# A change to a kernel

A Trainium2 kernel in Tile. Each change is traced through the code before it is run; then its result is given, and at the end why.

## The inputs

The reference program's inputs, by name, type and shape:

~~~text
x: float32 [4, 64, 64, 128]
L0_conv_in_proj_w: float32 [512, 128]
L0_conv_conv_w: float32 [256, 1, 3, 3]
L0_conv_conv_b: float32 [256]
L0_conv_x_proj_weight: float32 [4, 40, 256]
L0_conv_dt_projs_weight: float32 [4, 256, 8]
L0_conv_dt_projs_bias: float32 [4, 256]
L0_conv_A_logs: float32 [1024, 16]
L0_conv_Ds: float32 [1024]
L0_conv_out_norm_w: float32 [256]
L0_conv_out_norm_b: float32 [256]
L0_conv_out_proj_w: float32 [128, 256]
L1_conv_w1: float32 [128, 128, 16, 2]
L1_conv_w2: float32 [128, 128, 16, 2]
L1_conv_ff_w0: float32 [128, 512]
L1_conv_ff_b0: float32 [512]
L1_conv_ff_w1: float32 [512, 128]
L1_conv_ff_b1: float32 [128]
L1_conv_ln_g: float32 [128]
L1_conv_ln_b: float32 [128]
L2_conv_key_w: float32 [1, 16, 16, 9, 2]
L2_conv_key_skip_w: float32 [1, 16]
L2_conv_key_skip_b: float32 [16]
L2_conv_query_w: float32 [1, 16, 16, 9, 2]
L2_conv_query_skip_w: float32 [1, 16]
L2_conv_query_skip_b: float32 [16]
L2_conv_value_w: float32 [1, 16, 16, 9, 2]
L2_conv_value_skip_w: float32 [1, 16]
L2_conv_value_skip_b: float32 [16]
L2_conv_proj_w: float32 [16, 1, 32, 17, 2]
L2_conv_proj_skip_w: float32 [16, 1]
L2_conv_proj_skip_b: float32 [1]
L2_conv_norm1_g: float32 [1]
L2_conv_norm1_b: float32 [1]
L2_conv_attn_norm_g: float32 [1]
L2_conv_attn_norm_b: float32 [1]
L2_conv_norm2_g: float32 [1]
L2_conv_norm2_b: float32 [1]
L2_conv_mixer_w1: float32 [1, 1, 32, 17, 2]
L2_conv_mixer_skip_w1: float32 [1, 1]
L2_conv_mixer_skip_b1: float32 [1]
L2_conv_mixer_norm_g1: float32 [1]
L2_conv_mixer_norm_b1: float32 [1]
L2_conv_mixer_w2: float32 [1, 1, 32, 17, 2]
L2_conv_mixer_skip_w2: float32 [1, 1]
L2_conv_mixer_skip_b2: float32 [1]
L2_conv_mixer_norm_g2: float32 [1]
L2_conv_mixer_norm_b2: float32 [1]
L2_conv_mixer_out_g: float32 [1]
L2_conv_mixer_out_b: float32 [1]
L3_conv_qkv_w: float32 [384, 128]
L3_conv_qkv_b: float32 [384]
L3_conv_rpb: float32 [4, 13, 13]
L3_conv_proj_w: float32 [128, 128]
L3_conv_proj_b: float32 [128]
~~~

## The kernel

This version passes the check below. Parts that the changes do not touch are left out, as marked.

~~~python
from contextlib import ExitStack
from copy import copy
import numpy as np
import concourse.bass as bass
import concourse.tile as tile
from concourse import mybir
from concourse.masks import make_identity
F32 = mybir.dt.float32
AF = mybir.ActivationFunctionType
ALU = mybir.AluOpType
AX = mybir.AxisListType
PSUM = bass.MemoryType.PSUM
P = 128
Q = 68
NB = 4
NT = 4096
DM = 128
NJ = NT // P
CH = 512
NCH = NT // CH
K4 = 4
NS = 16
class Shared:
    def __init__(self, tc, pool, A):
        nc = tc.nc
        self.nc, self.tc = nc, tc
        self.ident = pool.tile([P, P], F32, name="ident")
        make_identity(nc, self.ident)
        self.gmat = pool.tile([P, P], F32, name="gmat")
        nc.sync.dma_start(self.gmat, A["c_gmat"])
        self.eps5 = pool.tile([P, 1], F32, name="eps5")
        nc.vector.memset(self.eps5, 1e-5)
    def rstd(self, pool, var, shape, tag):
        r = pool.tile(shape, F32, name=tag)
        self.nc.scalar.activation(r, var, AF.Sqrt, bias=self.eps5[: shape[0]])
        self.nc.vector.reciprocal(r, r)
        return r
    def group_norm(self, src, psum, small, keep=None, tag="gt"):
        nc = self.nc
        st = small.tile([P, NCH, 6], F32, name="gn_st")
        for c in range(NCH):
            ps = psum.tile([P, CH], F32, name="gn_ps", tag=tag)
            for q in range(4):
                nc.tensor.transpose(ps[:, q * P : (q + 1) * P], src(4 * c + q), self.ident)
            nc.vector.bn_stats(st[:, c, :], ps)
            if keep is not None:
                nc.scalar.copy(keep[:, c * CH : (c + 1) * CH], ps)
        return self.group_scale(st, psum, small, tag)
    def group_scale(self, st, psum, small, tag):
        nc = self.nc
        mv = small.tile([P, 2], F32, name="gn_mv")
        nc.vector.bn_aggr(mv, st)
        gm = psum.tile([P, 1], F32, name="gn_gm", tag=tag)
        nc.tensor.matmul(gm, lhsT=self.gmat, rhs=mv[:, 0:1], start=True, stop=True)
        gms = small.tile([P, 1], F32, name="gn_gms")
        nc.vector.tensor_copy(gms, gm)
        d = small.tile([P, 1], F32, name="gn_d")
        nc.vector.tensor_tensor(d, mv[:, 0:1], gms, ALU.subtract)
        nc.vector.scalar_tensor_tensor(d, d, d, mv[:, 1:2], ALU.mult, ALU.add)
        gv = psum.tile([P, 1], F32, name="gn_gv", tag=tag)
        nc.tensor.matmul(gv, lhsT=self.gmat, rhs=d, start=True, stop=True)
        s = self.rstd(small, gv, [P, 1], "gn_s")
        o = small.tile([P, 1], F32, name="gn_o")
        nc.vector.scalar_tensor_tensor(o, gms, -1.0, s, ALU.mult, ALU.mult)
        return s, o
def layer0(sh, A, x_in, x_out, scr):
    tc, nc = sh.tc, sh.nc
    with ExitStack() as ctx:
        pool = lambda name, bufs, **kw: ctx.enter_context(tc.tile_pool(name=name, bufs=bufs, **kw))
        wp = pool("l0w", 1)
        tmp = pool("l0tmp", 2)
        small = pool("l0small", 2)
        ps = pool("l0ps", 1, space=PSUM)
        psx = pool("l0psx", 3, space=PSUM)
        psm = pool("l0psm", 1, space=PSUM)
        psy = pool("l0psy", 1, space=PSUM)
        w_in = wp.tile([P, 4, P], F32, name="w_in")
        nc.sync.dma_start(w_in, A["in_proj"].rearrange("i (m d) -> i m d", d=P))
        cols = wp.tile([P, 32], F32, name="cols")
# ... lines 80 to 84 left out
        conv_nb = wp.tile([P, 2], F32, name="conv_nb")
        nc.vector.tensor_scalar(conv_nb, conv_b, -1.0, None, ALU.mult)
        w_x = wp.tile([P, 2, K4, 40], F32, name="w_x")
        nc.sync.dma_start(w_x, A["x_proj"].rearrange("(s p) k c -> p s k c", p=P))
        w_dt = wp.tile([65, K4, 2 * P], F32, name="w_dt")
# ... lines 90 to 92 left out
        xds = [wp.tile([65, CH], F32, name=f"xd{n}") for n in range(2)]
        for xd in xds:
# ... lines 95 to 97 left out
        w_out = wp.tile([P, 2, P], F32, name="w_out")
        nc.sync.dma_start(w_out, A["out_proj"].rearrange("(s p) o -> p s o", p=P))
        sel = wp.tile([40, 4, P], F32, name="sel")
        nc.sync.dma_start(sel, A["c_sel"])
        diag = wp.tile([P, 2, 32], F32, name="diag")
        nc.sync.dma_start(diag, A["c_diag"])
        A_neg = wp.tile([P, K4, 2, NS], F32, name="A_neg")
# ... lines 105 to 107 left out
        D_sum = wp.tile([P, 2], F32, name="D_sum")
        nc.vector.tensor_reduce(D_sum, Ds.rearrange("p k s -> p s k"), AX.X, ALU.add)
        D_diag = wp.tile([P, 2, P], F32, name="D_diag")
        for s in range(2):
            nc.vector.tensor_scalar(D_diag[:, s, :], sh.ident, D_sum[:, s : s + 1], None, ALU.mult)
        taps = wp.tile([P, 2, 9, P], F32, name="taps")
# ... lines 114 to 117 left out
        def before(b, bank, later):
            st = small.tile([P, NCH, 6], F32, name="gn_st")
            for c in range(NCH):
                yield "f"
                t = tmp.tile([P, 4, DM], F32, name="xs", tag="t2", bufs=4)
# ... lines 123 to 131 left out
            for c in range(NCH):
                yield "f"
                r0, r1 = max(8 * c - 1, 0), min(8 * c + 9, 64)
                j0, j1 = r0 // 2, (r1 + 1) // 2
                t = tmp.tile([P, 6, DM], F32, name="xt", bufs=1)
                nc.sync.dma_start(t[:, 0 : j1 - j0], tiles(x_in(b)[j0 * P : j1 * P, :]))
                pad = tmp.tile([P, 2, 10, 66], F32, name="pad")
# ... lines 139 to 144 left out
                xn = tmp.tile([P, 6 * P], F32, name="xn", bufs=1)
# ... lines 146 to 174 left out
                for s in range(2):
                    yield "z"
                    zp = bank("zp")
                    nc.tensor.matmul(zp, lhsT=w_in[:, 2 + s, :], rhs=xn[:, o : o + CH], start=True, stop=True)
                    silu(zp, 0.0, 0.0, scr(f"z{b % 3}")[s, :, c * CH : (c + 1) * CH], later, (0, 0, 1))
                    for t in range(9):
                        if t % 3 == 0:
                            yield "c"
# ... lines 183 to 195 left out
        def silu(v, bias, minus, dst, later, wait):
            e = tmp.tile([P, CH], F32, name="e", tag="t2", bufs=4)
            def product():
                nc.vector.scalar_tensor_tensor(e, v, bias, e, ALU.add, ALU.mult)
                nc.sync.dma_start(dst, e)
            later("act0", nc.scalar.activation, e, v, AF.Exp, scale=-1.0, bias=minus)
            later("act1", nc.scalar.activation, e, e, AF.Ln, bias=1.0, slots=1 + wait[0])
            later("act0" if wait[1] else "act2", nc.scalar.activation, e, e, AF.Exp, scale=-1.0, slots=1 + wait[1])
            later("dve", product, slots=1 + wait[2])
            return e
        def by_columns(xo, dst, c):
            xw = tmp.tile([P, 64, 8], F32, name="xw", tag="t2", bufs=4)
            nc.scalar.copy(xw, xo.rearrange("p (h w) -> p w h", w=64))
            nc.sync.dma_start(dst.rearrange("p (w h) -> p w h", h=64)[:, :, 8 * c : 8 * c + 8], xw)
        def after(b, st, later):
            mv = small.tile([P, NJ, 2], F32, name="ln_mv")
# ... lines 212 to 217 left out
            for c in range(NCH):
                yield "f"
                rows = slice(c * CH, (c + 1) * CH)
                y = tmp.tile([P, 4, 2 * P], F32, name="yf", tag="t4", bufs=4)
                nc.sync.dma_start(y, tiles(scr(f"y2{b % 2}")[rows, :]))
                z = tmp.tile([P, 2, CH], F32, name="zf", tag="t4", bufs=4)
# ... lines 224 to 231 left out
                yg = tmp.tile([P, 2, CH], F32, name="yg", bufs=1)
                for s in range(2):
                    yield "x"
                    pt = psx.tile([P, CH], F32, name="pg", tag="x")
                    for q in range(4):
                        nc.tensor.transpose(pt[:, q * P : (q + 1) * P], y[:, q, s * P : (s + 1) * P], sh.ident)
                    norm = dict(scale=on_w[:, s : s + 1], bias=on_b[:, s : s + 1])
                    later("act0", nc.scalar.activation, yg[:, s, :], pt, AF.Identity, **norm)
                yield "f"
                xr = tmp.tile([P, 4, DM], F32, name="xr", tag="t2", bufs=4)
                nc.sync.dma_start(xr, tiles(x_in(b)[rows, :]))
                nc.gpsimd.tensor_tensor(yg, yg, z, ALU.mult)
                yield "x"
                op = psx.tile([P, CH], F32, name="op", tag="x").rearrange("p (q d) -> p q d", q=4)
# ... lines 246 to 251 left out
        def residual(b, rows, xr, op):
            nc.vector.tensor_tensor(xr, xr, op, ALU.add)
            nc.sync.dma_start(tiles(x_out(b)[rows, :]), xr)
        def fetch(b, k, c):
            u = tmp.tile([P, 2, CH], F32, name="u")
            pc = NCH - 1 - c if k >= 2 else c
            nc.sync.dma_start(
                u, scr(f"xw{b % 2}" if k % 2 else f"xr{b % 2}")[:, :, pc * CH : (pc + 1) * CH].rearrange("s p t -> p s t")
            )
            return u, (u[:, :, ::-1] if k >= 2 else u)
        def inputs(k, c, u):
            xd_ps = spare("xd_ps")[0:40, :]
            for s in range(2):
                nc.tensor.matmul(xd_ps, lhsT=w_x[:, s, k, :], rhs=u[:, s, :], start=(s == 0), stop=(s == 1))
            yield
            xd = xds[c % 2]
            nc.scalar.copy(xd[0:40, :], xd_ps)
            bd = scr(f"B{(NCH * k + c) % 3}")
            nc.sync.dma_start(bd, xd[8:24, :])
            yield xd, bd
            delta = tmp.tile([P, 2, CH], F32, name="delta")
            for s in range(2):
                dp = spare("dp")
                nc.tensor.matmul(dp, lhsT=w_dt[:, k, s * P : (s + 1) * P], rhs=xd, start=True, stop=True)
                yield
                nc.scalar.activation(delta[:, s, :], dp, AF.Exp)
                nc.scalar.activation(delta[:, s, :], delta[:, s, :], AF.Ln, bias=1.0)
                yield
                nc.vector.scalar_tensor_tensor(delta[:, s, :], delta[:, s, :], 88.0, dp, ALU.min, ALU.max)
                yield
            du = tmp.tile([P, 2, CH], F32, name="du")
            nc.gpsimd.tensor_tensor(du, delta, u, ALU.mult)
            yield delta, du
        def broadcast(bd, g):
            Bb = tmp.tile([P, 4, CH], F32, name="Bb", bufs=3)
            nc.sync.dma_start(Bb, bd[4 * g : 4 * g + 4, :].partition_broadcast(P))
            return Bb
        spare = lambda name: psm.tile([P, CH], F32, name=name, tag="m")
        ring = [0]
        def any_bank(name):
            ring[0] += 1
            return spare(name) if ring[0] % 4 == 0 else psx.tile([P, CH], F32, name=name, tag="x")
        for _ in before(0, any_bank, lambda place, f, *a, slots=1, **kw: f(*a, **kw)):
            pass
        units = [(b, k, c) for b in range(NB) for k in (1, 3, 0, 2) for c in range(NCH)]
        per = len(units) // NB
        u, v = fetch(*units[0])
        coming = inputs(*units[0][1:], v)
        next(coming)
        xd, bd = next(coming)
        Bb = broadcast(bd, 0)
        for ready in coming:
            pass
        LAG = 7
        queue = []
        copied = None
        def transposed():
            nonlocal copied
            todo, copied = copied, None
            pt = None
            if queue:
                G = queue[0]
                q = G["q"]
                G["q"] += 1
                pt = ps.tile([P, 4, 2, P], F32, name="pt")
                for j in range(4):
                    t0 = q * P + j * 32
                    for s in range(2):
                        nc.tensor.transpose(
                            pt[:, j, s, :], G["h"][:, s, t0 : t0 + 32, :].rearrange("p t n -> p (t n)"), sh.ident
                        )
                if q == 3:
                    queue.pop(0)
            if todo is not None:
                products(*todo)
            if pt is not None:
                hT = tmp.tile([P, 4, 2 * P], F32, name="hT")
                copied = G, q, hT
                return lambda: nc.scalar.copy(hT, pt.rearrange("p j s d -> p j (s d)"))
            return lambda: None
        def products(G, q, hT):
            U = G["unit"]
# ... lines 334 to 336 left out
            if U["yT"][e] is None:
                U["yT"][e] = psy.tile([P, 2, 2 * P], F32, name=f"yT{e}")
# ... lines 339 to 375 left out
        sides = []
        ends = {}
        taken = 0
        CRS = {3: 0, 4: 1, 10: 2, 11: 3}
        BUSY = (*CRS, 5, 6, 7, 8, 9)
        todo = {}
        slot = 0
        def later(place, f, *a, slots=1, **kw):
            todo.setdefault((slot + slots, place), []).append(lambda: f(*a, **kw))
        def flush(place, at=None):
            for f in todo.pop((slot if at is None else at, place), ()):
                f()
        def flush_all():
            for at in range(slot, slot + 6):
                for place in ("dve", "act0", "act1", "act2"):
                    flush(place, at)
        def weights(Ws, g, rev, cr):
            W = Ws[g] = tmp.tile([P, 16, 32], F32, name="W", bufs=4)
            nc.vector.tensor_tensor(
                W,
                cr.rearrange("p (a t) -> p a t", t=32),
                diag[:, rev : rev + 1, :].to_broadcast([P, 16, 32]),
                ALU.mult,
            )
        with tc.manual_schedule(engines=order):
            for i, (b, k, c) in enumerate(units):
                if i % per == 0:
                    ln_st = small.tile([P, NJ, 1, 6], F32, name="ln_st")
                    if b + 1 < NB:
                        sides.append(Side(before(b + 1, spare, later), 17 + 8 * 15, NS * i, 29 * NS))
                rev = k >= 2
                pc = NCH - 1 - c if rev else c
                dst = lambda n, pc=pc, b=b: tiles(scr(f"y2{b % 2}" if n == 2 else f"y{n}")[pc * CH : (pc + 1) * CH, :])
                delta, du = ready
                if c == 0:
                    state = small.tile([P, 2, NS], F32, name="state")
# ... lines 412 to 415 left out
                for n in range(NS):
                    slot = NS * i + n
                    g, q = divmod(n, 4)
                    if q == 0:
# ... lines 420 to 424 left out
                        h = tmp.tile([P, 2, CH, 4], F32, name="h", bufs=3)
                        G = dict(unit=unit, g=g, h=h, q=0)
                    dB = tmp.tile([P, 2, CH], F32, name="dB", bufs=3)
                    nc.gpsimd.tensor_tensor(dB, du, B_now[:, q : q + 1, :].to_broadcast([P, 2, CH]), ALU.mult)
                    flush("dve")
                    if i + 1 < len(units) and n in (8, 10):
                        next(coming)
                    for s in range(2):
                        dA = psx.tile([P, CH], F32, name="dA", tag="x")
# ... lines 434 to 437 left out
                        if s == 0 and i + 1 < len(units):
                            if n == 6:
                                xd_next, bd_next = next(coming)
                            if n in (7, 9):
                                next(coming)
                        flush(f"act{s}")
                    copy = transposed() if slot >= LAG else (lambda: None)
# ... lines 445 to 449 left out
                    if n in CRS:
                        cr = spare("cr")
                        nc.tensor.matmul(cr, lhsT=sel[:, CRS[n], :], rhs=xd[0:40, :], start=True, stop=True)
                        later("dve", weights, Ws, CRS[n], int(rev), cr)
# ... lines 454 to 463 left out
                    if i + 1 < len(units):
                        if n == 1:
                            u_next, v_next = fetch(*units[i + 1])
                        if n == 5:
                            coming = inputs(*units[i + 1][1:], v_next)
                        if n in (5, 6, 8):
                            next(coming)
                        if n == 12:
                            ready = next(coming)
                    if n == 10:
                        y = unit["y"] = tmp.tile([P, 4, 2 * P], F32, name="y", tag="t4", bufs=4)
# ... lines 475 to 478 left out
                        elif k != 1:
                            nc.sync.dma_start(y, dst(1 if k == 3 else 0))
                    inside = any(d.inside for d in sides)
                    free = n not in BUSY and not inside and slot >= taken
                    for d in sides:
                        if d.need == "c":
                            ok = n == 14 or d.inside
                        else:
                            at = dict(f=True, x=n in (4, 6, 8, 10), m=free, z=free and n == 12)
                            ok = d.due(slot) and at[d.need]
                        if ok:
                            taken = slot + {"z": 2, "c": 3}.get(d.need, taken - slot)
                            d.step()
                            break
                    sides = [d for d in sides if d.need]
                if i + 1 < len(units):
                    u, xd, bd = u_next, xd_next, bd_next
# ... lines 496 to 504 left out
class Side:
    def __init__(self, pieces, count, first, slots):
        self.pieces, self.count, self.first, self.slots = pieces, count, first, slots
        self.done, self.run = 0, 0
        self.need = next(pieces)
    @property
    def inside(self):
        return self.need == "c" and self.run % 3 > 0
    def due(self, slot):
        return slot >= self.first and self.done * self.slots <= (slot - self.first) * self.count
    def step(self):
        self.done += 1
        self.run = self.run + 1 if self.need == "c" else 0
        self.need = next(self.pieces, None)
    def finish(self, flush):
        while self.need:
            flush()
            self.step()
        flush()
def layer1_weights(sh, A, wp):
    nc = sh.nc
    w = {}
    for name in ("w1", "w2"):
        w[name] = wp.tile([P, 16, 2, P], F32, name=name)
        nc.sync.dma_start(w[name], A[name])
    w["ff0"] = wp.tile([P, 4, P], F32, name="ff0")
    nc.scalar.dma_start(w["ff0"], A["ff_w0"].rearrange("i (f k) -> i f k", k=P))
    w["ff1"] = wp.tile([P, 4, P], F32, name="ff1")
    nc.scalar.dma_start(w["ff1"], A["ff_w1"].rearrange("(f k) o -> k f o", k=P))
    w["b0"] = wp.tile([P, 4], F32, name="b0")
    nc.scalar.dma_start(w["b0"], A["ff_b0"])
    w["rows"] = wp.tile([P, 3, P], F32, name="rows1")
    nc.scalar.dma_start(w["rows"], A["l1_rows"].partition_broadcast(P))
    w["an"] = wp.tile([P, 96], F32, name="c_an1")
    nc.scalar.dma_start(w["an"], A["c_an1"])
    w["sy"] = wp.tile([P, 256], F32, name="c_sy1")
    nc.scalar.dma_start(w["sy"], A["c_sy1"])
    return w
def layer1_image(sh, w, pools, x_dram, x_out):
    nc = sh.nc
    big, tmp, small, ps = pools
    x = big.tile([P, NJ, DM], F32, name="x1")
    load_image(nc, x, x_dram)
    s_, o_ = sh.group_norm(lambda j: x[:, j, :], ps, small, tag="a")
    o8 = small.tile([P, 1], F32, name="o8")
    nc.vector.tensor_scalar(o8, o_, 8.0, None, ALU.mult)
    hT = big.tile([P, NT], F32, name="hT", bufs=1)
    for axis in range(2):
        if axis == 0:
            xa = x
        else:
            xa = big.tile([P, NJ, DM], F32, name="xa", bufs=1)
# ... lines 557 to 559 left out
        U = tmp.tile([P, 64, 3, 16], F32, name="U1", bufs=1)
        for g in range(NJ // 4):
            pu = ps.tile([P, 4 * 96], F32, name="pu", tag="a")
# ... lines 563 to 568 left out
        G = tmp.tile([P, 64, 16, 2], F32, name="G1", bufs=1)
        wm = w["w1"] if axis == 0 else w["w2"]
        for g in range(4):
            pg = ps.tile([P, 4, 2, 64], F32, name="pg", tag="b")
# ... lines 573 to 581 left out
        for g in range(4):
            pt = ps.tile([P, 4, P], F32, name="pt", tag="a")
# ... lines 584 to 586 left out
            GT = tmp.tile([P, 4, P], F32, name="GT1")
            nc.scalar.copy(GT, pt)
            for q in range(0, 4, 2):
                ph = ps.tile([P, 8, 64], F32, name="ph", tag="b")
# ... lines 591 to 605 left out
    for c in range(NCH):
        h1 = tmp.tile([P, 4, CH], F32, name="h1")
        for f in range(4):
            pf = ps.tile([P, CH], F32, name="pf", tag="a")
            nc.tensor.matmul(pf, lhsT=w["ff0"][:, f, :], rhs=hT[:, c * CH : (c + 1) * CH], start=True, stop=True)
            nc.scalar.activation(h1[:, f, :], pf, AF.Relu, bias=w["b0"][:, f : f + 1])
        po = ps.tile([P, 4, DM], F32, name="po", tag="b")
# ... lines 613 to 618 left out
        h2 = tmp.tile([P, 4, DM], F32, name="h2")
        nc.vector.tensor_tensor(h2, po, row(0), ALU.add)
        st = small.tile([P, 4, 6], F32, name="ln_st")
        mv = small.tile([P, 4, 2], F32, name="ln_mv")
# ... lines 623 to 635 left out
def load_image(nc, x, x_dram):
    for q in range(4):
        nc.sync.dma_start(
            x[:, 8 * q : 8 * q + 8, :], x_dram[1024 * q : 1024 * q + 1024, :].rearrange("(j p) d -> p j d", p=P)
        )
def layer1(sh, A, x_in, x_out):
    tc, nc = sh.tc, sh.nc
    with ExitStack() as ctx:
        pool = lambda name, bufs, **kw: ctx.enter_context(tc.tile_pool(name=name, bufs=bufs, **kw))
        wp = pool("l1w", 1)
        pools = pool("l1big", 2), pool("l1tmp", 2), pool("l1small", 2), pool("l1ps", 4, space=PSUM)
        w = layer1_weights(sh, A, wp)
        for b in range(NB):
            layer1_image(sh, w, pools, x_in(b), x_out(b))
def layer2_weights(sh, A, wp, setup, ps, wt):
    nc = sh.nc
    w = {}
    def load(name, shape, src, pool=wp, eng=nc.sync):
        w[name] = pool.tile(shape, F32, name=name)
        eng.dma_start(w[name], src)
        return w[name]
# ... lines 657 to 666 left out
    for name, n0, n1 in (("wqk", 0, 1), ("wvp", 2, 4)):
        w[name] = wp.tile([P, 8], F32, name=name)
# ... lines 669 to 672 left out
    w["i_fan"] = wp.tile([64, 2, 64], F32, name="i_fan")
    for a in range(2):
        nc.vector.tensor_copy(w["i_fan"][:, a, :], sh.ident[:64, :64])
    w["i_sum"] = wp.tile([P, 64], F32, name="i_sum")
    nc.vector.tensor_tensor(w["i_sum"], sh.ident[:, 0:64], sh.ident[:, 64:128], ALU.add)
    w["ones"] = wp.tile([P, P], F32, name="ones")
    nc.vector.memset(w["ones"], 1.0)
    w["tokM"] = wp.tile([P, P], F32, name="tokM")
# ... lines 681 to 684 left out
    def three(name):
        return load(name, [Q, 32, 16], A[name], setup, nc.scalar)
# ... lines 687 to 691 left out
    W = setup.tile([Q, 32, 16], F32, name="Wpv")
# ... lines 693 to 701 left out
    W2 = setup.tile([Q, 32, 2, 8], F32, name="Wpv2")
    nc.vector.tensor_copy(W2, W.rearrange("p r (h e) -> p r e h", e=2))
    for g in range(4):
        pw = ps.tile([P, Q], F32, name="pw", tag="a")
        nc.tensor.transpose(pw, W2[:, 8 * g : 8 * g + 8].rearrange("p r e h -> p (r e h)"), sh.ident[:Q, :Q])
        wr = setup.tile([P, Q], F32, name="wr", bufs=2)
        nc.vector.tensor_copy(wr, pw)
        nc.sync.dma_start(wt[8 * g : 8 * g + 8].rearrange("r e (h m) -> (r e h) m", m=Q), wr)
    t = setup.tile([1, 16], F32, name="dc_t")
    nc.vector.tensor_tensor(t, pa[0:1, 0, :], rows[0:1, 4], ALU.add)
    nc.vector.tensor_tensor(t, t, rows[0:1, 3], ALU.mult)
    w["dc"] = wp.tile([1, 1], F32, name="dc")
# ... lines 714 to 730 left out
    ):
        w[name] = wp.tile([P, 3, 16], F32, name=name)
        tt(w[name], a0, b0, ALU.mult)
        t = setup.tile([P, 3, 16], F32, name="qk_t")
# ... lines 735 to 738 left out
    w["Wb"] = wp.tile([P, 16], F32, name="Wb")
# ... lines 740 to 743 left out
    def __init__(self, nc):
        self.nc, self.free, self.t, self.first = nc, {}, 0.0, None
# ... lines 746 to 757 left out
        self.free[name] = end
        self.first = self.first or name
        self.t = end + land
    def __getattr__(self, name):
        engine = getattr(self.nc, name)
        class Engine:
            def __getattr__(_, op):
                f = getattr(engine, op)
                def call(*args, **kw):
                    r = f(*args, **kw)
                    self.spend(name, op, args[0] if args else kw["out"])
                    return r
                return call
        return Engine()
# ... lines 772 to 787 left out
def layer2_image(sh, w, pools, x_in, x_out, scr, wt, parity):
    nc = sh.nc
    big, tmp, small, ps = pools
    T = [P, NJ, DM]
# ... lines 792 to 795 left out
    own = lambda shape, name, pool=small: pool.tile(shape, F32, name=f"{name}_{parity}")
    col = lambda name: own([P, NJ], name)
    large = lambda name, shape=T: big.tile(shape, F32, name=name, tag="big", bufs=7)
    held = lambda shape, name: ps.tile(shape, F32, name=name, tag=f"held{parity}", bufs=1)
# ... lines 800 to 819 left out
    def norm_scale(var, n, name):
        sc = col(name)
        nc.scalar.activation(sc, var, AF.Sqrt, bias=sh.eps5)
        yield True
        nc.vector.reciprocal(sc, sc)
        ts(sc, sc, scal(n), None, ALU.mult)
        return sc
    def minus_mean(mu, sc, name):
        sf = col(name)
        stt(sf, mu, -1.0, sc, ALU.mult, ALU.mult)
        return sf
    def affine(out, src, sc, sf, c):
        for j in range(8 * c, 8 * c + 8):
            if sf is None:
                nc.scalar.activation(out[:, j, :], src[:, j, :], AF.Copy, scale=sc[:, j : j + 1])
            else:
                nc.scalar.activation(
                    out[:, j, :], src[:, j, :], AF.Identity, scale=sc[:, j : j + 1], bias=sf[:, j : j + 1]
                )
    def dft_y(src):
        U = large("U2", [P, 64, 2, 32])
        for g in range(NJ // 4):
            pu = ps.tile([P, 4, P], F32, name="pu", tag="a")
            for q in range(4):
                nc.tensor.matmul(pu[:, q, :], lhsT=src[:, 4 * g + q, :], rhs=w["an"], start=True, stop=True)
            nc.scalar.copy(U[:, 8 * g : 8 * g + 8].rearrange("p t q r -> p (t q r)"), pu.rearrange("p q m -> p (q m)"))
            yield g == 7
        return U
    def synthesis(Z, put):
        def columns(g0):
            S = tmp.tile([P, 4, 2, P], F32, name="S2", bufs=3)
            for e in range(0, 4, 2):
                pa = ps.tile([P, 2, 256], F32, name="pa", tag="a")
# ... lines 853 to 863 left out
        S = columns(0)
        yield False
        for g0 in range(0, 16, 4):
            S_next = columns(g0 + 4) if g0 < 12 else None
            for u in range(2):
                pb = ps.tile([P, 4, DM], F32, name="pb", tag="b")
# ... lines 870 to 878 left out
            S = S_next
            yield g0 == 12
    def at(t, u, g0):
        return t.rearrange("p (g u) c -> p u g c", u=2)[:, u, g0 : g0 + 4, :]
    xg = large("xg")
# ... lines 884 to 886 left out
    for c in range(NCH):
        pg = ps.tile([P, CH], F32, name="pg", tag="a")
# ... lines 889 to 894 left out
    pso = ps.tile([P, 2, DM], F32, name="pso", tag="a")
# ... lines 896 to 924 left out
    pc = ps.tile([P, 66], F32, name="pc", tag="a")
# ... lines 926 to 940 left out
    U = yield from dft_y(xg)
    Xs = own([P, 32, Q], "Xs", tmp)
    for g in range(8):
        px = ps.tile([64, 4, Q], F32, name="px", tag="b")
# ... lines 945 to 956 left out
    XG = w["XG"][parity]
# ... lines 958 to 968 left out
    for v, r0, r1 in ((1, 0, 8), (2, 8, 9), (0, 9, 16), (3, 16, 17), (0, 17, 24), (1, 24, 32), (None, 0, 0)):
        nr = r1 - r0
        if nr:
            V = tmp.tile([66, 64, 8], F32, name="V2", tag="S2", bufs=3)
            pv = ps.tile([66, 64, nr], F32, name="pv", tag="a")
# ... lines 974 to 983 left out
    pT = ps.tile([P, 5, 64], F32, name="pT", tag="a")
    for n in range(5):
        nc.tensor.transpose(pT[:, n, :], XG[:, n, :], sh.ident[:64, :64])
    TT = own([P, 5, 64], "TT")
    nc.vector.tensor_copy(TT, pT)
    G = own([64, 64], "G2")
    stt(G, pG, scT[:64], sc_row[:64], ALU.mult, ALU.mult)
    yield True
    Z = large("Z2", [P, 4, 16, 64])
    H = [P, 16, 64]
# ... lines 994 to 1004 left out
    SH = [P, 8, 64]
    S = own(SH, "Sc", tmp)
    pG2 = ps.tile([P, 64], F32, name="pG2", tag="a")
# ... lines 1008 to 1010 left out
    psc = ps.tile(SH, F32, name="psc", tag="b")
# ... lines 1012 to 1034 left out
    PT = own([P, 4, 2, 64], "PT", tmp)
    pp = ps.tile([P, 4, P], F32, name="pp", tag="b")
# ... lines 1037 to 1051 left out
    pbt = ps.tile([P, 64], F32, name="pbt", tag="a")
    nc.tensor.matmul(pbt, lhsT=Pb.rearrange("p u s -> p (u s)"), rhs=w["i_sum"], start=True, stop=True)
    BD = w["BD"][parity]
    for u in range(2):
        nc.vector.tensor_copy(BD[64 * u : 64 * u + 64, 64 * u : 64 * u + 64], pbt[64 * u : 64 * u + 64, :])
    BI = own([P, P], "BI")
    stt(BI, BD, scT, sh.ident, ALU.mult, ALU.add)
    yield True
    pbs = ps.tile([P, 1], F32, name="pbs", tag="a")
# ... lines 1061 to 1064 left out
    for c in range(NCH):
        part = slice(c * CH, (c + 1) * CH)
        pk = ps.tile([P, CH], F32, name="pk", tag="b")
# ... lines 1068 to 1077 left out
    for g in range(4):
        pz = ps.tile([Q, 8, 64], F32, name="pz", tag="b")
        for e in range(8):
            r = 8 * g + e
            wr = tmp.tile([P, 8, Q], F32, name="wr2", bufs=3)
# ... lines 1083 to 1086 left out
            WX = tmp.tile([P, 8, Q], F32, name="WX", bufs=3)
# ... lines 1088 to 1115 left out
    def spectral(src, mix):
        U = yield from dft_y(src)
        Zm = own([Q, 64, 32], "Zp", tmp)
        for g in range(4):
            px = ps.tile([Q, 16, 32], F32, name="pq", tag="b")
# ... lines 1121 to 1177 left out
def layer2(sh, A, x_in, x_out, scr, wt):
    tc, nc = sh.tc, sh.nc
    with ExitStack() as ctx:
        pool = lambda name, bufs, **kw: ctx.enter_context(tc.tile_pool(name=name, bufs=bufs, **kw))
        wp = pool("l2w", 1)
        ps = pool("l2ps", 3, space=PSUM)
        with tc.tile_pool(name="l2set", bufs=1) as setup:
            w = layer2_weights(sh, A, wp, setup, ps, wt)
        for name, shape in (("XG", [64, 5, P]), ("BD", [P, P])):
            w[name] = [wp.tile(shape, F32, name=f"{name}{n}") for n in range(2)]
# ... lines 1188 to 1195 left out
        free = [0, 1]
        def image(b):
            n = free.pop(0)
            yield from layer2_image(paced, w, pools, x_in(b), x_out(b), (scr(n), scr(2 + n)), wt, n)
            free.append(n)
        with tc.manual_schedule(engines=engines):
            paced.nc.in_turn((image(b) for b in range(NB)), 2)
def layer3(sh, A, x_in, out, v_pads):
    tc, nc = sh.tc, sh.nc
    tt = nc.vector.tensor_tensor
    with ExitStack() as ctx:
        pool = lambda name, bufs, **kw: ctx.enter_context(tc.tile_pool(name=name, bufs=bufs, **kw))
        wp = pool("l3w", 1)
# ... lines 1209 to 1216 left out
        ):
            w[name] = wp.tile(shape, F32, name=name)
            nc.sync.dma_start(w[name], src)
        scale = 32**-0.5
        qb = wp.tile([P, 1], F32, name="qb")
        nc.vector.tensor_scalar(qb, w["qkv_b"][:, 0:1], scale, None, ALU.mult)
        kps = [wp.tile([P, 70, 70], F32, name=f"kp{n}") for n in range(2)]
        zero = wp.tile([70, 3, P], F32, name="zero")
# ... lines 1225 to 1232 left out
        big, tmp, small = pool("l3big", 2), pool("l3tmp", 2), pool("l3small", 4)
        psS, psT = pool("l3psS", 2, space=PSUM), pool("l3psT", 2, space=PSUM)
        psO, psM = pool("l3psO", 1, space=PSUM), pool("l3psM", 1, space=PSUM)
        NU = NB * 32
        image = {}
        def front(b):
            x = big.tile([P, NJ, DM], F32, name="x3")
            load_image(nc, x, x_in(b))
            xn = big.tile([P, NT], F32, name="xn3")
            image[b] = x, xn
            yield
            st = small.tile([P, NCH, 6], F32, name="gn_st", bufs=2)
            for c in range(NCH):
                pg = psM.tile([P, CH], F32, name="pg3", tag="m")
# ... lines 1247 to 1257 left out
            for c in range(NCH):
                pv = psM.tile([P, 4, P], F32, name="pv3", tag="m")
# ... lines 1260 to 1267 left out
                vt = tmp.tile([P, 4, P], F32, name="vt")
# ... lines 1269 to 1273 left out
            for c in range(NCH):
                pk = psM.tile([P, CH], F32, name="pk3", tag="m")
# ... lines 1276 to 1285 left out
        def queries(b, by):
            pq = psM.tile([P, CH], F32, name="pq3", tag="m")
# ... lines 1288 to 1290 left out
            q = tmp.tile([P, 8, 64], F32, name="q3")
# ... lines 1292 to 1298 left out
            V = tmp.tile([98, 8, 2, P], F32, name="V3", bufs=3)
# ... lines 1300 to 1304 left out
        def transpose(U, e, copy):
            pt = psT.tile([98, 2, 2, P], F32, name="pt3")
            for half in range(2):
                for hp in range(2):
                    nc.tensor.transpose(pt[:, half, hp, :], U["S"][:, e, hp, 98 * half : 98 * half + 98], sh.ident)
            U["PT"][e] = tmp.tile([98, 2, 2, P], F32, name="PT3", bufs=4)
            copy(U["PT"][e], pt)
        def project(b, by, OT):
            pj = psM.tile([P, 4, DM], F32, name="pj3", tag="m")
# ... lines 1314 to 1321 left out
            ot = tmp.tile([P, 4, DM], F32, name="ot3")
# ... lines 1323 to 1326 left out
        units = {}
        later = []
        pieces = iter(())
        with tc.manual_schedule(engines=engines):
# ... lines 1331 to 1333 left out
            for s in range(NU + 6):
# ... lines 1335 to 1338 left out
                if s - 2 in units:
                    U = units[s - 2]
# ... lines 1341 to 1343 left out
                if s - 1 in units:
                    U = units[s - 1]
                    sm = U["sm"] = small.tile([P, 4], F32, name="sm3")
# ... lines 1347 to 1350 left out
                if s < NU:
                    q, V = rows[s // 4]
                    ps = psS.tile([P, 2, CH], F32, name="ps3")
# ... lines 1354 to 1366 left out
                if s < NU:
                    S = tmp.tile([P, 2, 2, 196], F32, name="S3", bufs=6)
# ... lines 1369 to 1374 left out
                    mx = small.tile([P, 4], F32, name="mx3")
# ... lines 1376 to 1380 left out
                if s - 5 in units:
                    U = units.pop(s - 5)
                    ob, op = divmod(s - 5, 32)
                    oy, o2 = divmod(op, 4)
                    if o2 == 0:
                        po = psO.tile([P, 8, 64], F32, name="po3")
# ... lines 1387 to 1397 left out
                    if o2 == 3:
                        OT = tmp.tile([P, 8, 64], F32, name="OT")
# ... lines 1400 to 1415 left out
def network(tc, A, out):
    nc = tc.nc
    with ExitStack() as ctx:
        const = ctx.enter_context(tc.tile_pool(name="const", bufs=1))
        dram = ctx.enter_context(tc.tile_pool(name="dram", bufs=1, space=bass.MemoryType.DRAM))
        sh = Shared(tc, const, A)
        x1, x2, x3 = ([dram.tile([NT, DM], F32, name=f"x{n}_{b}") for b in range(NB)] for n in (1, 2, 3))
        scr = [dram.tile([NT, DM], F32, name=f"scr{n}") for n in range(4)]
        wt = dram.tile([32, 2, 8 * Q], F32, name="wt2")
        l0 = {n: dram.tile([NT, 2 * P], F32, name=f"l0_{n}") for n in ("y0", "y1", "y20", "y21", "y3")}
        l0 |= {n: dram.tile([2, P, NT], F32, name=f"l0_{n}") for n in ("xr0", "xr1", "xw0", "xw1", "z0", "z1", "z2")}
        l0 |= {f"B{n}": dram.tile([NS, CH], F32, name=f"l0_B{n}") for n in range(3)}
        layer0(sh, A, lambda b: A["x"][b], lambda b: x1[b], l0.__getitem__)
        layer1(sh, A, lambda b: x1[b], lambda b: x2[b])
        layer2(sh, A, lambda b: x2[b], lambda b: x3[b], lambda n: scr[n], wt)
        v_pads = [dram.tile([70, 70, DM], F32, name=f"l3_v{n}") for n in range(2)]
        layer3(sh, A, lambda b: x3[b], lambda b: out[b], v_pads)
def constants():
    c = {}
    c["c_gmat"] = np.kron(np.eye(32), np.full((4, 4), 0.25))
    sel = np.zeros((40, 4, 32, 4))
    for n in range(NS):
        sel[24 + n, n // 4, :, n % 4] = 1.0
    c["c_sel"] = sel.reshape(40, 4, P)
    c["c_diag"] = np.repeat(np.stack([np.eye(32), np.eye(32)[::-1]], 1), 4, axis=0)
# ... lines 1441 to 1470 left out
    bd = np.stack([np.kron(np.eye(2), np.cos(th).T), np.kron(np.eye(2), np.sin(th).T)])
# ... lines 1472 to 1536 left out
    def quad(blocks):
        q = np.zeros((4, 17) + blocks[0].shape[1:], np.float32)
        for n, v in enumerate(blocks):
            q[n, : len(v)] = v
        return q.reshape((Q,) + q.shape[2:])
# ... lines 1542 to 1586 left out
def kernel(**inputs):
# ... lines 1588 to 1590 left out
    arrays, A = {}, {}
    for name, a in {**constants(), **lay_out({k: np.asarray(v) for k, v in inputs.items()})}.items():
        arrays[f"in_{name}"] = a
        A[name] = nc.dram_tensor(f"in_{name}", a.shape, mybir.dt.from_np(a.dtype), kind="ExternalInput").ap()
    out = nc.dram_tensor("out", (4, NT, DM), F32, kind="ExternalOutput").ap()
# ... lines 1596 to 1600 left out
~~~

## The check

Each version is built for the chip and then run in the instruction-level simulator with its race detector on. The run must end, and the outputs must be finite and agree with the reference within bounds. A version can fail by a data race, a semaphore race, a deadlock, NaN or inf, wrong values, a read of memory that it has not written, or a refusal by the build. The simulator fills memory that was never written with NaN and refuses most reads of bytes that still belong to an earlier tile. Tile gives a tile its slot at its first write; tiles of one tag take their slots in the order in which the code first writes them, while other ready work may be reordered; a deadlock over slots is found when the kernel is built.

## Change 1, to the kernel above

~~~diff
--- before.py
+++ after.py
@@ -19,6 +19,7 @@
 CH = 512
 NCH = NT // CH
 K4 = 4
+WD = P * CH + P
 NS = 16
 class Shared:
     def __init__(self, tc, pool, A):
@@ -97,10 +98,11 @@
         exp_and_ln = lambda: nc.scalar.preload_act_table_set("natural_log_exp_and_others")
         w_out = wp.tile([P, 2, P], F32, name="w_out")
         nc.sync.dma_start(w_out, A["out_proj"].rearrange("(s p) o -> p s o", p=P))
-        sel = wp.tile([40, 4, P], F32, name="sel")
-        nc.sync.dma_start(sel, A["c_sel"])
-        diag = wp.tile([P, 2, 32], F32, name="diag")
-        nc.sync.dma_start(diag, A["c_diag"])
+        zeros = wp.tile([P, WD // P], F32, name="zeros")
+        nc.vector.memset(zeros, 0.0)
+        for name in ("W00", "W01", "W10", "W11"):
+            for g in range(4):
+                nc.sync.dma_start(scr(name)[g].rearrange("(p f) -> p f", p=P), zeros)
         A_neg = wp.tile([P, K4, 2, NS], F32, name="A_neg")
         nc.sync.dma_start(A_neg, A["A_logs"].rearrange("(k s p) n -> p k s n", k=K4, s=2))
         nc.scalar.activation(A_neg, A_neg, AF.Exp)
@@ -118,7 +120,7 @@
         def before(b, bank, later):
             st = small.tile([P, NCH, 6], F32, name="gn_st")
             for c in range(NCH):
-                yield "f"
+                yield "l"
                 t = tmp.tile([P, 4, DM], F32, name="xs", tag="t2", bufs=4)
                 nc.sync.dma_start(t, tiles(x_in(b)[c * CH : (c + 1) * CH, :]))
                 yield "m"
@@ -130,7 +132,7 @@
             s_, o_ = sh.group_scale(st, psm, small, "m")
             exp_and_ln()
             for c in range(NCH):
-                yield "f"
+                yield "l"
                 r0, r1 = max(8 * c - 1, 0), min(8 * c + 9, 64)
                 j0, j1 = r0 // 2, (r1 + 1) // 2
                 t = tmp.tile([P, 6, DM], F32, name="xt", bufs=1)
@@ -177,9 +179,9 @@
                     zp = bank("zp")
                     nc.tensor.matmul(zp, lhsT=w_in[:, 2 + s, :], rhs=xn[:, o : o + CH], start=True, stop=True)
                     silu(zp, 0.0, 0.0, scr(f"z{b % 3}")[s, :, c * CH : (c + 1) * CH], later, (0, 0, 1))
+                for s in range(2):
                     for t in range(9):
-                        if t % 3 == 0:
-                            yield "c"
+                        yield "c"
                         if t == 0:
                             pm = bank("cv")
                         dy, dx = divmod(t, 3)
@@ -216,7 +218,7 @@
             rs = sh.rstd(small, mv[:, :, 1], [P, NJ], "ln_r")
             exp_and_ln()
             for c in range(NCH):
-                yield "f"
+                yield "l"
                 rows = slice(c * CH, (c + 1) * CH)
                 y = tmp.tile([P, 4, 2 * P], F32, name="yf", tag="t4", bufs=4)
                 nc.sync.dma_start(y, tiles(scr(f"y2{b % 2}")[rows, :]))
@@ -231,8 +233,8 @@
                     )
                 yg = tmp.tile([P, 2, CH], F32, name="yg", bufs=1)
                 for s in range(2):
-                    yield "x"
-                    pt = psx.tile([P, CH], F32, name="pg", tag="x")
+                    yield "m"
+                    pt = spare("pg")
                     for q in range(4):
                         nc.tensor.transpose(pt[:, q * P : (q + 1) * P], y[:, q, s * P : (s + 1) * P], sh.ident)
                     norm = dict(scale=on_w[:, s : s + 1], bias=on_b[:, s : s + 1])
@@ -241,8 +243,8 @@
                 xr = tmp.tile([P, 4, DM], F32, name="xr", tag="t2", bufs=4)
                 nc.sync.dma_start(xr, tiles(x_in(b)[rows, :]))
                 nc.gpsimd.tensor_tensor(yg, yg, z, ALU.mult)
-                yield "x"
-                op = psx.tile([P, CH], F32, name="op", tag="x").rearrange("p (q d) -> p q d", q=4)
+                yield "m"
+                op = spare("op").rearrange("p (q d) -> p q d", q=4)
                 for q in range(4):
                     for s in range(2):
                         nc.tensor.matmul(
@@ -259,7 +261,7 @@
                 u, scr(f"xw{b % 2}" if k % 2 else f"xr{b % 2}")[:, :, pc * CH : (pc + 1) * CH].rearrange("s p t -> p s t")
             )
             return u, (u[:, :, ::-1] if k >= 2 else u)
-        def inputs(k, c, u):
+        def inputs(k, c, u, par):
             xd_ps = spare("xd_ps")[0:40, :]
             for s in range(2):
                 nc.tensor.matmul(xd_ps, lhsT=w_x[:, s, k, :], rhs=u[:, s, :], start=(s == 0), stop=(s == 1))
@@ -268,7 +270,12 @@
             nc.scalar.copy(xd[0:40, :], xd_ps)
             bd = scr(f"B{(NCH * k + c) % 3}")
             nc.sync.dma_start(bd, xd[8:24, :])
-            yield xd, bd
+            Wd = scr(f"W{k // 2}{par}")
+            for g in range(4):
+                flat = Wd[g, 31 : 31 + 32 * 2047] if k >= 2 else Wd[g, 0 : 32 * 2049]
+                cells = flat.rearrange("(t r) -> t r", t=32)[:, 0:2017:32].rearrange("t (n a) -> n a t", n=4)
+                nc.sync.dma_start(cells, xd[24 + 4 * g : 28 + 4 * g, :].rearrange("n (a t) -> n a t", t=32))
+            yield bd, Wd
             delta = tmp.tile([P, 2, CH], F32, name="delta")
             for s in range(2):
                 dp = spare("dp")
@@ -296,9 +303,9 @@
         units = [(b, k, c) for b in range(NB) for k in (1, 3, 0, 2) for c in range(NCH)]
         per = len(units) // NB
         u, v = fetch(*units[0])
-        coming = inputs(*units[0][1:], v)
+        coming = inputs(*units[0][1:], v, 0)
         next(coming)
-        xd, bd = next(coming)
+        bd, Wd = next(coming)
         Bb = broadcast(bd, 0)
         for ready in coming:
             pass
@@ -376,8 +383,7 @@
         sides = []
         ends = {}
         taken = 0
-        CRS = {3: 0, 4: 1, 10: 2, 11: 3}
-        BUSY = (*CRS, 5, 6, 7, 8, 9)
+        BUSY = range(6, 11)
         todo = {}
         slot = 0
         def later(place, f, *a, slots=1, **kw):
@@ -389,20 +395,12 @@
             for at in range(slot, slot + 6):
                 for place in ("dve", "act0", "act1", "act2"):
                     flush(place, at)
-        def weights(Ws, g, rev, cr):
-            W = Ws[g] = tmp.tile([P, 16, 32], F32, name="W", bufs=4)
-            nc.vector.tensor_tensor(
-                W,
-                cr.rearrange("p (a t) -> p a t", t=32),
-                diag[:, rev : rev + 1, :].to_broadcast([P, 16, 32]),
-                ALU.mult,
-            )
         with tc.manual_schedule(engines=order):
             for i, (b, k, c) in enumerate(units):
                 if i % per == 0:
                     ln_st = small.tile([P, NJ, 1, 6], F32, name="ln_st")
                     if b + 1 < NB:
-                        sides.append(Side(before(b + 1, spare, later), 17 + 8 * 15, NS * i, 29 * NS))
+                        sides.insert(0, Side(before(b + 1, spare, later), 17 + 8 * 27, NS * i, 28 * NS))
                 rev = k >= 2
                 pc = NCH - 1 - c if rev else c
                 dst = lambda n, pc=pc, b=b: tiles(scr(f"y2{b % 2}" if n == 2 else f"y{n}")[pc * CH : (pc + 1) * CH, :])
@@ -427,7 +425,7 @@
                     dB = tmp.tile([P, 2, CH], F32, name="dB", bufs=3)
                     nc.gpsimd.tensor_tensor(dB, du, B_now[:, q : q + 1, :].to_broadcast([P, 2, CH]), ALU.mult)
                     flush("dve")
-                    if i + 1 < len(units) and n in (8, 10):
+                    if i + 1 < len(units) and n in (9, 11):
                         next(coming)
                     for s in range(2):
                         dA = psx.tile([P, CH], F32, name="dA", tag="x")
@@ -436,9 +434,9 @@
                             h[:, s, :, q], dA, dB[:, s, :], state[:, s, n : n + 1], ALU.mult, ALU.add
                         )
                         if s == 0 and i + 1 < len(units):
-                            if n == 6:
-                                xd_next, bd_next = next(coming)
-                            if n in (7, 9):
+                            if n == 7:
+                                bd_next, Wd_next = next(coming)
+                            if n in (8, 10):
                                 next(coming)
                         flush(f"act{s}")
                     copy = transposed() if slot >= LAG else (lambda: None)
@@ -447,10 +445,9 @@
                     if n == 1:
                         for f in ends.pop("state", []):
                             f()
-                    if n in CRS:
-                        cr = spare("cr")
-                        nc.tensor.matmul(cr, lhsT=sel[:, CRS[n], :], rhs=xd[0:40, :], start=True, stop=True)
-                        later("dve", weights, Ws, CRS[n], int(rev), cr)
+                    if q == 2:
+                        W = Ws[g] = tmp.tile([P, 16, 32], F32, name="W", bufs=4)
+                        nc.sync.dma_start(W, Wd[g, 0 : P * CH].rearrange("(p a t) -> p a t", p=P, t=32))
                     if q == 3:
                         queue.append(G)
                     if c < NCH - 1 and q == 2 and g > 0:
@@ -464,11 +461,11 @@
                     if i + 1 < len(units):
                         if n == 1:
                             u_next, v_next = fetch(*units[i + 1])
-                        if n == 5:
-                            coming = inputs(*units[i + 1][1:], v_next)
-                        if n in (5, 6, 8):
+                        if n == 6:
+                            coming = inputs(*units[i + 1][1:], v_next, (i + 1) % 2)
+                        if n in (6, 7, 9):
                             next(coming)
-                        if n == 12:
+                        if n == 13:
                             ready = next(coming)
                     if n == 10:
                         y = unit["y"] = tmp.tile([P, 4, 2 * P], F32, name="y", tag="t4", bufs=4)
@@ -478,21 +475,20 @@
                                 nc.sync.dma_start(y[64 * r : 64 * r + 64], src[r, :, 4 * c : 4 * c + 4, :])
                         elif k != 1:
                             nc.sync.dma_start(y, dst(1 if k == 3 else 0))
-                    inside = any(d.inside for d in sides)
+                    inside = [d for d in sides if d.inside]
                     free = n not in BUSY and not inside and slot >= taken
+                    able = dict(f=False, l=False, m=free, z=free and n != 5, c=free and n == 11)
+                    for d in inside or [d for d in sides if able[d.need] and d.due(slot)][:1]:
+                        taken = slot + dict(m=1, z=2, c=3)[d.need]
+                        d.step()
                     for d in sides:
-                        if d.need == "c":
-                            ok = n == 14 or d.inside
-                        else:
-                            at = dict(f=True, x=n in (4, 6, 8, 10), m=free, z=free and n == 12)
-                            ok = d.due(slot) and at[d.need]
-                        if ok:
-                            taken = slot + {"z": 2, "c": 3}.get(d.need, taken - slot)
+                        if d.need in ("f", "l") and d.due(slot):
+                            if d.need == "l":
+                                d.free_at = slot + 3
                             d.step()
-                            break
                     sides = [d for d in sides if d.need]
                 if i + 1 < len(units):
-                    u, xd, bd = u_next, xd_next, bd_next
+                    u, bd, Wd = u_next, bd_next, Wd_next
                 if i % per == per - 1:
                     slot += 1
                     for d in sides:
@@ -505,13 +501,13 @@
 class Side:
     def __init__(self, pieces, count, first, slots):
         self.pieces, self.count, self.first, self.slots = pieces, count, first, slots
-        self.done, self.run = 0, 0
+        self.done, self.run, self.free_at = 0, 0, first
         self.need = next(pieces)
     @property
     def inside(self):
-        return self.need == "c" and self.run % 3 > 0
+        return self.need == "c" and self.run % 9 > 0
     def due(self, slot):
-        return slot >= self.first and self.done * self.slots <= (slot - self.first) * self.count
+        return slot >= self.free_at and self.done * self.slots <= (slot - self.first) * self.count
     def step(self):
         self.done += 1
         self.run = self.run + 1 if self.need == "c" else 0
@@ -1424,6 +1420,7 @@
         wt = dram.tile([32, 2, 8 * Q], F32, name="wt2")
         l0 = {n: dram.tile([NT, 2 * P], F32, name=f"l0_{n}") for n in ("y0", "y1", "y20", "y21", "y3")}
         l0 |= {n: dram.tile([2, P, NT], F32, name=f"l0_{n}") for n in ("xr0", "xr1", "xw0", "xw1", "z0", "z1", "z2")}
+        l0 |= {f"W{n}": dram.tile([4, WD], F32, name=f"l0_W{n}") for n in ("00", "01", "10", "11")}
         l0 |= {f"B{n}": dram.tile([NS, CH], F32, name=f"l0_B{n}") for n in range(3)}
         layer0(sh, A, lambda b: A["x"][b], lambda b: x1[b], l0.__getitem__)
         layer1(sh, A, lambda b: x1[b], lambda b: x2[b])
@@ -1433,11 +1430,6 @@
 def constants():
     c = {}
     c["c_gmat"] = np.kron(np.eye(32), np.full((4, 4), 0.25))
-    sel = np.zeros((40, 4, 32, 4))
-    for n in range(NS):
-        sel[24 + n, n // 4, :, n % 4] = 1.0
-    c["c_sel"] = sel.reshape(40, 4, P)
-    c["c_diag"] = np.repeat(np.stack([np.eye(32), np.eye(32)[::-1]], 1), 4, axis=0)
     a = 2 * np.pi * np.outer(np.arange(64), np.arange(16)) / 64
     c["c_an1"] = np.kron(np.eye(2), np.concatenate([np.sin(a), np.cos(a), -np.sin(a)], 1) / 8)
     al = np.where(np.arange(16) == 0, 1.0, 2.0) / 8
~~~

### Trace

**Step 1. The hunks in order.**
- `WD = P * CH + P` = 65536 + 128 = 65664.
- `sel` and `diag` leave `wp`. `zeros` [128, 513] enters and is stored into 4 rows of each of four DRAM tiles W00 to W11.
- `before` and `after`: the load pieces become `"l"`. The conv loop gets its own `for s` and yields `"c"` at each of 9 taps. `pg` and `op` move from `psx` tag x to the single `psm` bank, tag m, with need `"m"`.
- `inputs` takes `par` and stores rows 24..39 of `xd` into diagonal cells of `Wd`. It yields `bd, Wd`.
- `CRS`, `weights` and the `cr` matmul go. `W` is loaded by DMA at q == 2.
- The `inputs` calls move one slot later, and `BUSY = range(6, 11)`.
- The side dispatcher is rewritten: first one m/z/c step, then every due f/l step. `Side` gets `free_at` and a run of 9.
- DRAM tiles are added and two constants removed.

**Step 2. Does the diagonal addressing match the old W?** The old W at partition p = 4t'+n holds C[4g+n, 32a+t] where t = t', or where t = 31−t' when reversed. The flat forward address is (4t'+n)·512 + 32a + t' = 2049t' + 32(16n+a). The code views 32 rows of 2049 and takes `0:2017:32`, which is 64 columns split as n=4, a=16. The last cell is 31·2049+2016 = 65535, and 32·2049 = 65568 ≤ 65664. Reversed: 31 + 2047t' + 32(16n+a), last 31+31·2047+2016 = 65504, with the slice ending at 31+65504 = 65535. Both sets of addresses match, and the source `"n (a t) -> n a t"` is [4,16,32], the same shape as the destination.

**Step 3. Are the other cells written?** `rearrange("(p f) -> p f", p=P)` gives 128×513 = 65664, a whole row. Sixteen stores cover all four tiles. k//2 picks W0x for k = 1, 0 and W1x for k = 3, 2, so the two diagonals never mix in one tile. `0 : P * CH` read as p,16,32 is the row's first 65536 elements. Element-wise stores make 2048 runs, far below the 65,535 descriptors per engine that the Trainium skill gives for SP queues.

**Step 4. Can a W buffer be overwritten while it is needed?** Unit i reads parity i%2 at n = 2, 6, 10, 14. `inputs` for unit i+1 writes parity (i+1)%2 at n=7 of unit i, and that buffer's last read was at n=14 of unit i−1. The start passes 0 for i=0. The order is sound in the code, and these are pool tiles whose accesses Tile orders.

**Step 5. Is W in SBUF before `products`, and are 4 buffers enough?** `LAG = 7`: group 0 is transposed in slots 7..10, so its products fall in 8..11; group 1 in 12..15, group 2 in 16..19, group 3 in 20..23. The loads are at slots 2, 6, 10, 14, then 18, 22. The load at 18 takes group 0's place, done at 11; the one at 30 takes group 3's, done at 23. The body of `products` is left out, but its calls come after the loads.

**Step 6. Are the `inputs` calls still in step?** There are nine yields. n=6 end: xd_ps. n=7, s=0: copy and `bd, Wd`; n=7 end: dp. n=8: Exp, Ln. n=9 top: stt; end: second dp. n=10: Exp, Ln. n=11 top: stt. n=13: delta, du. The bank m is held from the end of 6 to the top of 11, which is exactly `range(6, 11)`.

**Step 7. The single bank m under the sides.** A conv run starts at n=11 and takes 9 slots: 11..15 and 0..3. Then `taken` = slot+3 is n=6, where `xd_ps` comes at the slot's end. The conv `silu` call is left out, but the former run ended at n=0 with `cr` at n=3, the same distance of 3. For z, the product runs at slot+2 and `taken` is slot+2; n=5 is excluded. For `pg`, the deferred activation runs at slot+1 and `taken` is slot+1. No overlap shows. SBUF changes by 2052 − 2048 − 256 bytes, a decrease. PSUM pools are unchanged.

**Step 8. The new dispatcher: can two pieces of one side run in one slot?** Formerly the loop did `d.step()` and `break`, so one step was made per slot. Now `for d in inside or [...][:1]` makes a step, and then `for d in sides: if d.need in ("f", "l") and d.due(slot)` looks at the same sides. A side whose m step has just left it at need `"f"` steps again in the same slot if still due. `free_at` is raised only by `"l"`, so it does not prevent this.

**Step 9. Which m piece is followed by f?** In `after`, the s=1 piece transposes into `pg` and ends with `later("act0", nc.scalar.activation, yg[:, s, :], pt, ...)`. With slots=1 this goes to `todo[(slot + 1, "act0")]`, emitted only in the next slot's `flush("act0")`. Then comes `yield "f"`, whose piece contains `nc.gpsimd.tensor_tensor(yg, yg, z, ALU.mult)`. Under the old `break` this came at slot+1 or later, at the slot's end, after the flush. Now it can be emitted in the same slot, before the write of `yg[:, 1, :]`. Tile orders by the order in the code, so the multiply reads a half that nothing has written.

**Step 10. Is the side still due after the second m step?** Due means done·slots ≤ (slot−first)·count, so the m step must be late by slots/count. The count and slots for `after` are left out. By the printed yields there are 5 pieces per chunk (l, m, m, f, m), at least 40 in all. If they are paced within one image of 512 slots, that is at most 12.8 slots a step. How long can m be blocked? In a unit with a conv run, m is last free at n=5, is busy at 6..10, the run holds 11..3, and `taken` blocks to 6. The next chance is n=11 of the following unit, about 21 slots later; with two consecutive runs it is about 37. `before` has 16 such runs in 28 units and stands first in the list through `insert(0, ...)`, so it also wins the open slots when due. So `after` falls behind by one to three steps repeatedly. At a window's opening it makes m at one slot, m at the next, and the f is already due in that second slot. With `after(0)` beside `before(2)` and `after(1)` beside `before(3)` there are 16 chunks where this can occur.

**Step 11. What does the read meet?** `yg` has `bufs=1` and is a new tile per chunk. On the first chunk its second half was never written; on later ones the bytes belong to the earlier `yg`. Either way it is the read that the simulator refuses. Were it let through, that half would also miss the product with z, since the activation would then overwrite it.

**Step 12. Remaining places.** `xr` is held longer under tag t2, and yf and zf under t4. From the printed users the live counts stay within 4, though a release order in unseen lines cannot be ruled out. `finish` flushes before every step, so the tail is safe.

**Step 13. Weighing.** The W path through DRAM closes in steps 2 to 5. The fault in steps 8 to 11 rests on printed lines, apart from the pace of `after`, whose plausible range makes it nearly certain. The expected failure is a read of the unwritten half of `yg`.

Verdict before the run: it reads memory that it has not written, or goes out of bounds (chance of passing: 14 in 100).

### Result

The version read memory that it had not written, or went out of bounds.

~~~text
RuntimeError: Attempt to read data for sbuf tensor yg_16798 (id: 1919) accessed memory that's partially uninitialized
~~~

## Trying a fix

Steps 8 and 9 found this fault. The message's `yg_16798` is a `yg` tile whose half `yg[:, 1, :]` still waits in `todo` when the multiply is emitted. A side stepped by the first loop must sit out the second loop of that slot, whatever its needs.

~~~diff
--- before.py
+++ after.py
@@ -479,9 +479,10 @@
                     free = n not in BUSY and not inside and slot >= taken
                     able = dict(f=False, l=False, m=free, z=free and n != 5, c=free and n == 11)
-                    for d in inside or [d for d in sides if able[d.need] and d.due(slot)][:1]:
+                    moved = inside or [d for d in sides if able[d.need] and d.due(slot)][:1]
+                    for d in moved:
                         taken = slot + dict(m=1, z=2, c=3)[d.need]
                         d.step()
                     for d in sides:
-                        if d.need in ("f", "l") and d.due(slot):
+                        if d not in moved and d.need in ("f", "l") and d.due(slot):
                             if d.need == "l":
                                 d.free_at = slot + 3
~~~

The second "m" piece of `after` now ends the side's turn, so `flush("act0")` of the next slot emits the write of `yg[:, 1, :]` before the "f" piece can run. The other side may still step in that slot. No tile or byte is added. The risks are a slot order under tags t2 and t4 that turns on left-out lines, and wrong values in the later images that the early stop hid. The paths that step 13 closes make a pass likely. Chance of passing: 77 in 100.

The patched version passed the check.

The run confirms that the message is gone and that the W path and the bank timing hold with the patch in. The patched version was not run on a chip. The patch cures the fault, and the other side may still take an "f" or "l" piece in that slot. It gives up a second step of the same side in one slot. `finish` needs no such mending, since it flushes before each step.

## Why change 1 failed

The rule comes from the code: `later` delays the emission itself, and Tile orders accesses as emitted, so a reader emitted before its writer does not wait for it. Before the change, the `break` after `d.step()` allowed one step per slot, and the next slot's `flush("act0")` came before any further piece.

A chip would give wrong values (not run): the activation would follow the multiply and leave half 1 without its factor z.

The trace in hindsight. Steps 8 and 9 decided it: they found the second dispatch in one slot and matched it with `slot + 1` in `later`, and both hold. Step 10 rested on left-out lines, since the `Side` for `after` and its start are not printed; its pace and its "16 chunks" were an estimate. The runs bear out that a late side did occur, but not how often. Step 12's counts for t2 and t4 also leaned on unseen lines; the patched version passes with those tags unchanged. The W addressing and the m-bank timing of steps 2 to 7 are likewise not contradicted, because that version keeps them and passes.

To carry over. When a hand-written dispatcher that made one step per slot is changed to make several, check the pieces that can now run in one slot for an access that an earlier piece only queues for a later slot, while a later piece already reads or overwrites the same bytes.
